# A change to a kernel

A Trainium2 kernel in raw Bass. Each change is traced through the code before it is run; then its result is given, and at the end why.

## The inputs

From the reference program:

~~~python
kernel_name = 'mk_decoder_postln_d1_seqx_r8_3276b5'
~~~

The reference program's inputs, by name, type and shape:

~~~text
x: float32 [8, 128, 128]
ctx_1024: float32 [8, 77, 128]
L0_attn_w_qkv: float32 [128, 384]
L0_attn_b_qkv: float32 [384]
L0_attn_w_out: float32 [128, 128]
L0_attn_b_out: float32 [128]
L0_xattn_Wq: float32 [128, 128]
L0_xattn_bq: float32 [128]
L0_xattn_Wk: float32 [128, 128]
L0_xattn_bk: float32 [128]
L0_xattn_Wv: float32 [128, 128]
L0_xattn_bv: float32 [128]
L0_xattn_Wo: float32 [128, 128]
L0_xattn_bo: float32 [128]
L0_ffn_gate_w: float32 [128, 8]
L0_ffn_w1: float32 [8, 128, 512]
L0_ffn_b1: float32 [8, 512]
L0_ffn_w2: float32 [8, 512, 128]
L0_ffn_b2: float32 [8, 128]
~~~

## The kernel

This version passes the check below. Parts that the changes do not touch are left out, as marked.

~~~python
from contextlib import ExitStack
import concourse.bass as bass
from concourse import mybir
F32 = mybir.dt.float32
I32 = mybir.dt.int32
U32 = mybir.dt.uint32
BF16 = mybir.dt.bfloat16
ACT = mybir.ActivationFunctionType
ALU = mybir.AluOpType
AX = mybir.AxisListType
P = 128
B, S, D = 8, 128, 128
H, HD = 16, 8
G, J = 4, 4
Q = 32
NQ = S // Q
W = 16
SK = 77
# ... lines 19 to 32 left out
def build(nc, t, out, slots):
    with ExitStack() as ctx:
        def sb(name, shape, dt=F32):
            return ctx.enter_context(nc.sbuf_tensor(name, shape, dt))
        def sem(name):
            return ctx.enter_context(nc.semaphore(name))
        ps = ctx.enter_context(nc.psum_tensor("ps", [P, 8, 512], F32))
        bank = lambda i: ps[:, i, :]
        BACK, FEAT, AV, OUT = 4, 5, 6, 7
        PLACE, SPARE = 0, 2
        UNITS = 2 * B
        ident = sb("ident", [P, P])
        ones = sb("ones", [P, P])
        same_row = sb("same_row", [P, Q])
        twice_bf = sb("twice_bf", [P, 2 * Q], BF16)
        s_twice_bf = sem("s_twice_bf")
# ... lines 49 to 62 left out
        s_wide = sem("s_wide")
        before = sb("before", [P, P], BF16)
# ... lines 65 to 69 left out
        head_mask = sb("head_mask", [P, J])
# ... lines 71 to 75 left out
        s_same_row = sem("s_same_row")
# ... lines 77 to 84 left out
        s_vx_zero = sem("s_vx_zero")
        s_v_zero = sem("s_v_zero")
        s_v_ones = sem("s_v_ones")
        s_pads = sem("s_pads")
        s_head_mask = sem("s_head_mask")
        w_qkv = sb("w_qkv", [D, 3 * D])
        w_out = sb("w_out", [D, D])
        w_cross = sb("w_cross", [D, 4, D])
        w_cross_t = sb("w_cross_t", [D, 4, D])
        bias_cols = sb("bias_cols", [P, 6])
# ... lines 95 to 103 left out
        s_small = sem("s_small")
        s_w_cross = sem("s_w_cross")
        s_w_late = sem("s_w_late")
        s_b2_all = sem("s_b2_all")
        s_wt_ps = sem("s_wt_ps")
        s_wt_sb = sem("s_wt_sb")
        s_b1_sb = sem("s_b1_sb")
        qx = sb("qx", [P, B, NQ, J, Q])
        qn = sb("qn", [P, B, S])
        kn = sb("kn", [P, B, S])
        kn_x = sb("kn_x", [P, B, SK + 3])
        v_sb = sb("v_sb", [S, B, J, W, G])
        vx = sb("vx", [P, B, NQ, J, W, G])
# ... lines 117 to 119 left out
        mx = sb("mx", [P, 2, 2, NQ])
# ... lines 121 to 128 left out
        def attention(name, n_keys, scale, masked, at):
            c = Chain()
            c.n_keys, c.scale, c.masked, c.at = n_keys, scale, masked, at
            c.q_bias = sb("q_bias_" + name, [P, 1])
            c.s_q_bias = sem(name + "_q_bias")
            c.s_out_bias = sem(name + "_out_bias")
            c.s_x_bo = sem(name + "_x_bo")
            c.s_q_ps = sem(name + "_q_ps")
            c.s_k_ps = sem(name + "_k_ps")
            c.s_v_ps = sem(name + "_v_ps")
            c.s_qn = sem(name + "_qn")
            c.s_qx_dve = sem(name + "_qx_dve")
            c.s_qx_pool = sem(name + "_qx_pool")
            c.s_kn = sem(name + "_kn")
            c.s_v_sb = sem(name + "_v_sb")
# ... lines 144 to 149 left out
        xt = sb("xt", [D, B, S])
# ... lines 151 to 155 left out
        cross = attention("cross", SK, HD ** -0.5, False, 1)
        self_.kn, cross.kn = kn, kn_x
        self_.kv_t, cross.kv_t = xt, context_t
        self_.w = (w_qkv[:, 0:D], w_qkv[:, D:2 * D], w_qkv[:, 2 * D:], w_out[:])
        cross.w = tuple(w_cross_t[:, i, :] for i in range(4))
        self_.to, cross.to = x1, x2
        chains = (self_, cross)
# ... lines 163 to 168 stand in the diff
        s_prob = sem("s_prob")
        s_pt = sem("s_pt")
        s_av_ps = sem("s_av_ps")
        s_av = sem("s_av")
# ... lines 173 to 186 left out
        cross.windows = tuple((SK * a, 0, SK) for a in range(NQ))
        self_.prob, cross.prob = prob, prob_x
        self_.sums = ((1, 2, 3, 0), (4, 2, 3, 32), (0, 2, 2, 0), (7, 2, 2, 64))
        self_.key_blocks = (1, 2, 0, 3)
        cross.sums = tuple((i, 3, NQ, 0) for i in range(3))
        cross.key_blocks = (0, 1, 2)
        self_.loads_v, cross.loads_v = ((0, 32), (1, 32), (2, 32), (3, 32)), ((0, 32), (1, 32), (2, SK - 64))
        s_x = [sem(f"s_x{half}") for half in range(2)]
        s_context = sem("s_context")
# ... lines 196 to 222 left out
        vx_flat = vx[:].rearrange("p b c j w g -> p (b c j w g)")
# ... lines 224 to 236 left out
        BATCHES = ((0, 4), (4, 6), (6, 8))
# ... lines 238 to 277 left out
        s_out = sem("s_out")
        s_xin = [sem(f"s_xin{j}") for j in range(NB)]
        s_xin_t = sem("s_xin_t")
        ROWS = B // 2
# ... lines 282 to 290 stand in the diff
        PAIRS = 2 * NCH
        def expert(packed, j):
            return (packed[j // PACK] // E ** (j % PACK)) % E
        block = ctx.enter_context(nc.Block())
        @block.sync
        def _(sp):
            for half in range(2):
                sp.dma_start(x0[:, halves(half), :], t["x"][halves(half)].rearrange("b s d -> s b d")).then_inc(s_x[half], 16)
# ... lines 299 to 306 stand in the diff
            for i, n in enumerate(("Wq", "Wk", "Wv", "Wo")):
                sp.dma_start(w_cross[:, i, :], t["L0_xattn_" + n]).then_inc(s_w_cross, 16)
            for i, v in ((2, t["L0_xattn_bq"]), (3, t["L0_xattn_bk"]), (5, t["L0_xattn_bv"])):
                sp.dma_start(bias_cols[:, i:i + 1], col(v)).then_inc(s_w_late, 16)
            sp.dma_start(bias_rows[:, 1, :], row(t["L0_xattn_bo"])).then_inc(s_w_late, 16)
            sp.dma_start(b1_rows[:], t["L0_ffn_b1"].rearrange("e (c p) -> (e c) p", p=P)).then_inc(s_w_late, 16)
            sp.dma_start(gate_w[:], t["L0_ffn_gate_w"]).then_inc(s_w_late, 16)
            def spread_values(c, half, heads):
                sp.wait_ge(c.s_v_sb, half + 1)
                if not c.masked:
                    sp.wait_ge(s_av_ps, (half + 1) * B)
                for j in heads:
# ... lines 319 to 324 stand in the diff
            def load_w2(first, after):
                sp.wait_ge(s_av_ps, after)
                sp.dma_start(w2_all[:, first:first + 2], t["L0_ffn_w2"][first:first + 2].rearrange("e (c p) d -> p e c d", p=P)).then_inc(s_w2_all, 16)
            load_w2(0, 4)
            load_w2(2, 6)
            spread_values(cross, 0, range(J))
            load_w2(4, 11)
            load_w2(6, 13)
            spread_values(cross, 1, range(J))
            sp.wait_ge(s_pad, 2)
            parts = slots.rearrange("(p n) r -> p (n r)", p=P)
            pads = pad[:].rearrange("p a r -> p (a r)")
            for first in range(0, SLOTS // P, PACK):
                end = min(first + PACK, SLOTS // P)
                sp.wait_ge(s_av_ps, UNITS + 2 + first // PACK)
                sp.dma_start(parts[:, first * RW:end * RW], pads[:, 0:(end - first) * RW]).then_inc(s_prefilled, 16)
            sp.wait_ge(s_av_ps, 2 * UNITS)
            sp.dma_start(w1_all, t["L0_ffn_w1"].rearrange("e d f -> d e f")).then_inc(s_w1_all, 16)
            sp.wait_ge(s_first_row, 1)
            row_of_block = lambda j: sp.value_load(first_row[0:1, j:j + 1], min_val=0, max_val=SLOTS - P)
            ahead = [row_of_block(j) for j in range(3)]
            for s_batch, (first, end) in zip(s_sorted, BATCHES):
                sp.wait_ge(s_batch, 16 * (end - first))
            for j in range(NB):
                row = ahead[j] if j < len(ahead) else row_of_block(j)
                sp.dma_start(xin[:, j, :], slots[bass.ds(row, P), :]).then_inc(s_xin[j], 16)
        @block.gpsimd
        def _(pool):
            g = nc.gpsimd
            g.memset(ones[:], 1.0).then_inc(s_ones, 1)
            g.iota(row_i[:], pattern=[[1, Q]], base=0, channel_multiplier=0).then_inc(s_iota, 1)
            pool.wait_ge(s_ones, 1)
            g.affine_select(out=ident[:], in_=ones[:], compare_op=ALU.is_equal, fill=0.0, base=0,
                            pattern=[[-1, P]], channel_multiplier=1).then_inc(s_ident, 1)
            for a, (at, _, n) in enumerate(self_.windows):
                last = g.iota(rel_i[:, at:at + n], pattern=[[1, n]], base=-Q if a else 0, channel_multiplier=0)
            last.then_inc(s_iota, 1)
# ... lines 362 to 370 stand in the diff
            g.memset(pad[:, :, 0:TOKEN], 0.0).then_inc(s_pad, 1)
            g.iota(pad[:, :, TOKEN:RW].bitcast(I32), pattern=[[0, PACK], [0, 1]], base=NO_TOKEN, channel_multiplier=0).then_inc(s_pad, 1)
            g.memset(prob_x[:], 0.0).then_inc(s_pads, 1)
            g.iota(sizes_i[:], pattern=[[P, B]], base=0, channel_multiplier=0).then_inc(s_sort_half, 1)
# ... lines 375 to 377 left out
            g.iota(starts_i[:], pattern=[[P, 16]], base=0, channel_multiplier=0).then_inc(s_bases, 1)
            for d in range(PACK):
                last = g.memset(weights[:, d:d + 1], float(E ** d))
# ... lines 381 to 388 stand in the diff
            g.tensor_copy(sizes[:], sizes_i[:]).then_inc(s_sort, 1)
            g.tensor_copy(blocks[:], blocks_i[:]).then_inc(s_sort, 1)
            g.affine_select(out=up_to[:], in_=up_to[:], compare_op=ALU.is_ge, fill=0.0, base=0,
# ... lines 392 to 395 left out
            def residual():
                pool.wait_ge(self_.s_out_bias, 1)
                g.tensor_tensor(x_bo[:], x0[:], out_bias[:, 0, :].unsqueeze(1).broadcast_to([S, B, D]), ALU.add).then_inc(self_.s_x_bo, 1)
            def residual_pair(k):
                pool.wait_ge(cross.s_out_bias, 1)
                pool.wait_ge(s_normed, k + 1)
                g.tensor_tensor(x_bo[:, of_pair(k), :], x1[:, of_pair(k), :], out_bias[:, 1, :].unsqueeze(1).broadcast_to([S, CH, D]),
                                ALU.add).then_inc(cross.s_x_bo, 1)
            def power(n):
# ... lines 405 to 415 stand in the diff
                    last = g.tensor_scalar(qx[:, of_pair(k), :, j, :].rearrange("p b a y -> p (b a) y"),
# ... lines 417 to 428 stand in the diff
                first, end = BATCHES[i]
                if i == 0:
                    pool.wait_ge(s_prefilled, 16 * -(-(SLOTS // P) // PACK))
                    pool.wait_ge(s_token, 1)
                pool.wait_ge(s_normed, NCH + end // CH)
                pool.wait_ge(s_routed, 2 * i + 2)
                for b in range(first, end):
# ... lines 436 to 457 left out
            pool.wait_ge(s_out, 16 * NB)
        @block.tensor
        def _(pe):
# ... lines 461 to 472 stand in the diff
            def scores(m):
                c, n = chains[m // UNITS], m % UNITS
# ... lines 475 to 483 stand in the diff
                    if n == 0:
                        pe.wait_ge(c.s_kn, 2)
                rows = [slice(Q * (2 * half + i), Q * (2 * half + i) + Q) for i in range(2)]
                to = [bank(pair(m) + i) for i in range(2)]
                if c.masked:
                    for i in range(2):
                        for h in range(2):
                            mm(to[i][64 * h:64 * h + 64, 0:320], twice_bf[rows[i], :], band[rows[i], :], start=True, stop=False,
                               tile_position=(rows[i].start, 64 * h), skip_group_check=True)
                for a, (at, key, size) in enumerate(c.windows):
                    for i in range(2):
                        for h in range(2):
                            last = mm(to[i][64 * h:64 * h + 64, at:at + size], qx[rows[i], b, a, 2 * h:2 * h + 2, :].rearrange("p j y -> p (j y)"),
                                      c.kn[rows[i], b, key:key + size], start=not c.masked, stop=not c.masked or a == NQ - 1,
                                      tile_position=(rows[i].start, 64 * h), skip_group_check=True)
                last.then_inc(s_scores, 1)
            def values(m):
# ... lines 501 to 509 stand in the diff
                if u == 0 and m >= 2:
                    pe.wait_ge(s_av, m // 2)
                size = 10 if c.masked else 3 * NQ
                blocks_of = pt[:, n % 4, 0:2 * size * Q].rearrange("p (g k y) -> p g k y", g=2, y=Q)
                for k, (i, (first, step, number, query)) in enumerate(zip(c.key_blocks, c.sums)):
                    for h in range(2):
                        o = bank(AV)[64 * h:64 * h + 64, u * S + query:u * S + query + number * Q]
                        last = mm(o, vx[:, b, i, :, :, 2 * u + h].rearrange("p j w -> p (j w)"), blocks_of[:, h, first:first + step * (number - 1) + 1:step, :],
                                  start=k == 0, stop=k == len(c.sums) - 1, tile_position=(0, 64 * h), skip_group_check=True)
                last.then_inc(s_av_ps, 1)
            def filler(b, n):
                for _ in range(n):
                    mm(bank(b), ones_bf[:], wide[:], start=True, stop=True)
            def back(n):
                if n == 0:
                    pe.wait_ge(cross.s_kn, 2)
                for i in range(CH):
                    pe.wait_ge(s_av, CH * n + i + 1)
                    for u in range(2):
                        at = i * 2 * S + u * S
                        last = tr(bank(BACK)[:, at:at + S], av_all[:, CH * (n % NCH) + i, u, :], ident[:])
                last.then_inc(s_back, 1)
            def features(n):
                pe.wait_ge(s_att, n + 1)
                for i in range(CH):
                    last = tr(bank(BACK)[:, i * S:(i + 1) * S], att[:, CH * (n % NCH) + i, :], ident[:])
                last.then_inc(s_att_t_ps, 1)
            def project_out(n):
                c, k = chains[n // NCH], n % NCH
                pe.wait_ge(c.s_x_bo, 1 if c.masked else k + 1)
                if n == 0:
                    pe.wait_ge(cross.s_v_sb, 1)
                mm(bank(OUT)[:, 0:CH * D], ident[:], x_bo[:, of_pair(k), :].rearrange("p b d -> p (b d)"), start=True, stop=False)
                pe.wait_ge(s_att_t, n + 1)
                for i in range(CH):
                    last = mm(bank(OUT)[:, i * D:(i + 1) * D], att_t[:, CH * k + i, :], c.w[3], start=False, stop=i == CH - 1)
                last.then_inc(s_out_ps, 1)
            def normed_features(n):
                c, k = chains[n // NCH], n % NCH
                pe.wait_ge(s_normed, n + 1)
                if n == 0:
                    pe.wait_ge(cross.s_v_sb, 2)
                elif n <= NCH:
                    pe.wait_ge(cross.s_qn, n)
                for i in range(CH):
                    last = tr(bank(FEAT)[:, i * S:(i + 1) * S], c.to[:, CH * k + i, :], ident[:])
                last.then_inc(s_feat_ps, 1)
            def next_queries(k):
                pe.wait_ge(s_feat, k + 1)
                mm(bank(FEAT)[:, CH * S:2 * CH * S], cross.w[0], xt[:, of_pair(k), :], start=True, stop=True).then_inc(cross.s_q_ps, 1)
            def gate(k):
                pe.wait_ge(s_feat, NCH + k + 1)
                for b in range(CH * k, CH * k + CH):
                    last = mm(bank(FEAT)[:, 2 * S + b * E:2 * S + (b + 1) * E], x2_t[:, b, :], gate_w[:], start=True, stop=True)
                last.then_inc(s_logits_ps, 1)
            def context_features():
                for half in range(2):
                    for i in range(ROWS):
                        last = tr(bank(BACK + half)[:, i * 96:i * 96 + SK], context[:, ROWS * half + i, :], ident[0:SK, 0:SK])
                    if half == 0:
                        last = tr(bank(BACK)[:, ROWS * 96:ROWS * 96 + E * FC], b1_rows[:], ident[0:E * FC, 0:E * FC])
                    last.then_inc(s_context_t_ps, 1)
            def keep_clock(b, n):
# ... lines 573 to 579 stand in the diff
                for i in range(ROWS):
# ... lines 581 to 619 stand in the diff
                    pe.wait_ge(s_prob, 2 * UNITS - 1)
                more = 1 if end == B else 0
                for back in range(1, end + more):
                    last = mm(bank(PLACE)[:, first * E:(end + more) * E], ones_bf[:], flat(B + first - back, B + end + more - back),
                              start=back == 1, stop=back == end + more - 1)
                    if back == 1:
                        mm(bank(PLACE)[:, first * E:end * E], before[:], flat(B + first, B + end), start=False, stop=False)
                last.then_inc(s_place_ps, 1)
            for m in range(2 * UNITS + 6):
# ... lines 629 to 642 stand in the diff
                    normed_features(n - 1)
                if n >= 0 and n < PAIRS and part == 1:
                    features(n)
                if n >= 1 and part == 1:
# ... lines 647 to 653 stand in the diff
                if m == 2 * UNITS - 1:
                    places(0)
                if m == 2 * UNITS + 2:
                    places(1)
                if m >= 2 * UNITS:
                    filler(SPARE, LAST_STEPS[m - 2 * UNITS])
            places(2)
            filler(SPARE, 6)
            def features_of_block(j):
# ... lines 663 to 665 left out
                tr(bank(6 + j % 2)[:, 0:P], xin[:, j, 0:D], ident[:]).then_inc(s_xin_t_ps, 1)
            def up(j, slot):
                pe.wait_ge(s_cur, j + 1)
                pe.wait_ge(s_xin_t, j + 1)
                for c in range(FC):
                    last = mm(bank(2 * slot + c // 2)[:, c % 2 * P:(c % 2 + 1) * P], w1_cur[:, slot, c * P:(c + 1) * P],
# ... lines 672 to 674 left out
            def down(j, slot, first=False):
                e = expert(packed, j)
                if not first:
                    pe.wait_ge(s_gated, j - 1)
                for c in range(FC):
                    if c % 2 == 0:
                        pe.wait_ge(s_hid, 2 * j + c // 2 + 1)
                    last = mm(bank(4 + slot)[:, 0:D], hid[:, slot, c, :], w2_all[:, bass.ds(e, 1), c, :].rearrange("p a n -> p (a n)"),
# ... lines 683 to 687 left out
            filler(SPARE, 6)
            pe.wait_ge(s_sorted[-1], 16 * CH)
            filler(SPARE, 6)
# ... lines 691 to 693 left out
            for j in range(1, NB):
                if j + 1 < NB:
                    features_of_block(j + 1)
                up(j, j % 2)
                down(j - 1, (j - 1) % 2, first=j <= 2)
            down(NB - 1, 0)
        @block.scalar
# ... lines 701 to 706 stand in the diff
                    act.wait_ge(self_.s_q_bias, 1)
                nc.scalar.activation(qn[:, halves(half), :].rearrange("p b s -> p (b s)"), bank(from_bank), ACT.Identity,
                                     bias=self_.q_bias[:], scale=self_.scale).then_inc(self_.s_qn, 1)
            def next_queries(k):
                act.wait_ge(cross.s_q_ps, k + 1)
                if k == 0:
# ... lines 713 to 718 stand in the diff
                    act.wait_ge(s_v_ones, 1)
                if not c.masked:
                    act.wait_ge(self_.s_vx[half], 16 * (J - 1 + half) * len(self_.loads_v))
# ... lines 722 to 731 stand in the diff
                for i in range(2):
                    for a, (at, _, size) in enumerate(c.windows):
                        o = c.prob[:, n % 2, i, at:at + size] if c.masked else c.prob[:, n % 2, i, a, 0:size]
                        last = nc.scalar.activation(o, bank(pair(m) + i)[:, at:at + size], ACT.Exp, bias=mx[:, m % 2, i, a:a + 1])
                last.then_inc(s_prob, 1)
            def read_values(b):
                act.wait_ge(s_av_ps, 2 * b + 2)
                copy(av_all[:, b % B].rearrange("p u s -> p (u s)"), bank(AV)[:, 0:2 * S]).then_inc(s_av, 1)
            def att_features(n):
                act.wait_ge(s_att_t_ps, n + 1)
                copy(att_t[:, of_pair(n % NCH), :].rearrange("p b s -> p (b s)"), bank(BACK)[:, 0:CH * S]).then_inc(s_att_t, 1)
            def normed_features(n):
                act.wait_ge(s_feat_ps, n + 1)
                to = xt if n < NCH else x2_t
                copy(to[:, of_pair(n % NCH), :].rearrange("p b s -> p (b s)"), bank(FEAT)[:, 0:CH * S]).then_inc(s_feat, 1)
            def exps_of_shifts(i):
                tiles = slice(*BATCHES[i])
                act.wait_ge(s_shifted, i + 1)
                nc.scalar.activation(exps[:, tiles, :], shifted[:, tiles, :], ACT.Exp).then_inc(s_exps, 1)
            def context_columns(half):
                act.wait_ge(s_context_t_ps, half + 1)
                copy(context_t[:, halves(half), 0:SK],
                     bank(BACK + half)[:, 0:ROWS * 96].rearrange("p (b s) -> p b s", s=96)[:, :, 0:SK]).then_inc(s_context_t, 1)
                if half == 0:
                    copy(b1_t[:], bank(BACK)[:, ROWS * 96:ROWS * 96 + E * FC]).then_inc(s_b1_sb, 1)
# ... lines 757 to 774 stand in the diff
                if m == 5:
                    values(cross, 0, OUT)
                    values(cross, 1, FEAT)
                if m >= 2 and m % 2 == 0 and m <= 2 * UNITS:
# ... lines 779 to 785 left out
                if m == 2 * UNITS - 1:
                    exps_of_shifts(0)
                if m == 2 * UNITS + 1:
# ... lines 789 to 791 left out
            def block_features(j):
                act.wait_ge(s_xin_t_ps, j + 1)
                copy(xin_t[:, j, :], bank(6 + j % 2)[:, 0:P]).then_inc(s_xin_t, 1)
# ... lines 795 to 808 left out
        def _(dve):
            v = nc.vector
            def query_bias(c):
                v.tensor_scalar(c.q_bias[:], bias_cols[:, 2 * c.at:2 * c.at + 1], c.scale, None, ALU.mult).then_inc(c.s_q_bias, 1)
            def keys(c, half, from_bank):
                dve.wait_ge(c.s_k_ps, half + 1)
# ... lines 815 to 825 stand in the diff
                dve.wait_ge(s_bias_ps, 2)
                v.tensor_tensor(out_bias[:, c.at, :], bank(OUT)[:, c.at * D:c.at * D + D], bias_rows[:, c.at, :], ALU.add).then_inc(c.s_out_bias, 1)
            def maxima(m):
                c = chains[m // UNITS]
# ... lines 830 to 832 left out
                if c.masked:
                    v.tensor_reduce(to[:, :, 1:3], both[:, :, 64:256].rearrange("p g (a k) -> p g a k", a=2), AX.X, ALU.max, negate=True)
                    v.tensor_reduce(to[:, :, 0:4:3], both.rearrange("p g (a k) -> p g a k", a=2)[:, :, :, 0:64], AX.X, ALU.max, negate=True).then_inc(s_mx, 1)
                else:
                    v.tensor_reduce(to, both[:, :, 0:NQ * SK].rearrange("p g (a k) -> p g a k", a=NQ), AX.X, ALU.max, negate=True).then_inc(s_mx, 1)
            def keys_first(m):
                c, n = chains[m // UNITS], m % UNITS
# ... lines 840 to 842 left out
                size = 2 * 320 if c.masked else 2 * NQ * 96
                of = c.prob[:, n % 2].rearrange("p g k -> p (g k)") if c.masked else c.prob[:, n % 2].rearrange("p g a k -> p (g a k)")
                v.transpose(pt[:, n % 4, 0:size], of).then_inc(s_pt, 1)
            def normalise(n):
                dve.wait_ge(s_back, n + 1)
                r = of_pair(n % NCH)
                back = bank(BACK).rearrange("p (b h w) -> p b h w", b=CH, w=W)
                v.reciprocal(rden[:, r, :].unsqueeze(3), back[:, :, :, HD:HD + 1]).then_inc(s_rden, 1)
                dve.wait_ge(s_rden, n + 1)
                v.tensor_tensor(att[:, r, :].rearrange("p b (h d) -> p b h d", d=HD), back[:, :, :, 0:HD],
                                rden[:, r, :].unsqueeze(3).broadcast_to([S, CH, H, HD]), ALU.mult).then_inc(s_att, 1)
            def layer_stats(n):
                dve.wait_ge(s_out_ps, n + 1)
                seqs = range(CH * (n % NCH), CH * (n % NCH) + CH)
                for i, b in enumerate(seqs):
                    last = v.bn_stats(stats[:, b, :], bank(OUT)[:, i * D:(i + 1) * D])
                last.then_inc(s_stats, 1)
                dve.wait_ge(s_stats, n + 1)
                for b in seqs:
# ... lines 862 to 864 left out
                r = of_pair(n % NCH)
                v.tensor_scalar(var_eps[:, r].unsqueeze(2), mv[:, r, 1:2], EPS, None, ALU.add).then_inc(s_var_eps, 1)
# ... lines 867 to 873 left out
            def choose(i):
# ... lines 875 to 878 left out
                dve.wait_ge(s_logits_ps, BATCHES[i][1] // CH)
# ... lines 880 to 885 left out
                v.scalar_tensor_tensor(ranked[:, tiles, :], shifted[:, tiles, :], 0.0, rank[:].unsqueeze(1).broadcast_to([P, n, E]),
                                       ALU.is_equal, ALU.mult).then_inc(s_ranked, 1)
# ... lines 888 to 891 left out
            def slots_of(i):
# ... lines 893 to 897 left out
                v.tensor_tensor(place[:, tiles, :], bank(PLACE)[:, 0:B * E].rearrange("p (b e) -> p b e", e=E)[:, tiles, :],
                                bases[:].unsqueeze(1).broadcast_to([P, n, E]), ALU.add).then_inc(s_placed, 1)
                dve.wait_ge(s_placed, i + 1)
                v.tensor_tensor(place[:, tiles, :], place[:, tiles, :], chosen[:, B + BATCHES[i][0]:B + BATCHES[i][1], :], ALU.mult).then_inc(s_mine, 1)
# ... lines 902 to 906 left out
                v.reciprocal(x2_rows[:, tiles, GATE:TOKEN], sum_exps[:, tiles].unsqueeze(2)).then_inc(s_routed, 1)
                dve.wait_ge(s_slot_f, i + 1)
                v.tensor_copy(slot_of[:, tiles], slot_f[:, tiles]).then_inc(s_routed, 1)
            def block_table():
                each_block = lambda a: a[0:1, :].unsqueeze(1).broadcast_to([1, 16, E])
                totals = bank(PLACE)[0:1, B * E:(B + 1) * E]
                v.tensor_tensor(reaches[:], totals.unsqueeze(2).broadcast_to([1, E, B]), sizes[0:1, :].unsqueeze(1).broadcast_to([1, E, B]),
# ... lines 914 to 917 left out
                v.tensor_tensor(below[:], up_to[:], n_blocks[0:1, :].unsqueeze(1).broadcast_to([1, E, E]), ALU.mult).then_inc(s_below, 1)
                v.tensor_scalar(gaps[:], n_blocks[:], -float(P), float(CAPACITY), ALU.mult, ALU.add).then_inc(s_gaps, 1)
# ... lines 920 to 922 left out
                v.tensor_tensor(ended[:], blocks[0:1, :].unsqueeze(2).broadcast_to([1, 16, E]), each_block(end_block), ALU.is_ge).then_inc(s_ended, 1)
                dve.wait_ge(s_ended, 1)
                dve.wait_ge(s_gaps, 1)
                v.tensor_tensor(skipped[:], ended[:], each_block(gaps), ALU.mult).then_inc(s_skipped, 1)
# ... lines 927 to 930 left out
                v.scalar_tensor_tensor(digits[:], n_ended[:].rearrange("p (a d) -> p a d", a=2), float(E - 1),
                                       weights[:].unsqueeze(1).broadcast_to([1, 2, PACK]), ALU.min, ALU.mult).then_inc(s_digits, 1)
# ... lines 933 to 936 left out
                dve.wait_ge(s_packs_f, 1)
                v.tensor_copy(packs[:], packs_f[:]).then_inc(s_packs, 1)
            v.memset(v_sb[:], 0.0).then_inc(s_v_zero, 1)
# ... lines 940 to 946 stand in the diff
            dve.wait_ge(s_same_row, 1)
            dve.wait_ge(s_const, 2)
            v.tensor_tensor(row_hot[:], same_row[:], row_f[:], ALU.mult).then_inc(s_row_of, 1)
# ... lines 950 to 952 left out
            v.tensor_scalar(rel[:], rel[:], row_of[:], None, ALU.subtract).then_inc(s_row_of, 1)
            dve.wait_ge(s_row_of, 3)
            v.tensor_tensor(rel[:], rel[:], rel[:], ALU.mult).then_inc(s_row_of, 1)
# ... lines 956 to 979 stand in the diff
                if n >= 0 and part == 0:
                    normalise(n)
                if n >= 0 and part == 2:
                    layer_stats(n)
                if m == 2 * UNITS - 2:
                    choose(0)
                if m == 2 * UNITS - 1:
                    slots_of(0)
                if m == 2 * UNITS:
                    choose(1)
                if m == 2 * UNITS + 2:
# ... lines 991 to 1001 left out
            def add_b2(j):
                dve.wait_ge(s_xin_t_ps, j + 1)
                v.scalar_tensor_tensor(xin[:, j, 0:D], row(b2_all[:, bass.ds(expert(packed, j), 1), :]), xin[:, j, GATE:TOKEN],
                                       xin[:, j, 0:D], ALU.mult, ALU.add).then_inc(s_plus_b2, 1)
            def block_out(j, slot, loads, first=False):
# ... lines 1007 to 1009 left out
                if not first:
# ... lines 1011 to 1015 left out
                if not first:
# ... lines 1017 to 1021 left out
                v.scalar_tensor_tensor(gated[:, slot, :], bank(4 + slot)[:, 0:D], xin[:, j, GATE:TOKEN], xin[:, j, 0:D],
                                       ALU.mult, ALU.add).then_inc(s_gated, 1)
# ... lines 1024 to 1030 left out
            def normalise_block(j, slot):
                dve.wait_ge(s_fin_rstd, j + 1)
                v.tensor_scalar(normed[:, j, :], gated[:, slot, :], mv[:, slot, 0:1],
                                rstd[:, slot:slot + 1], ALU.subtract, ALU.mult).then_inc(s_fin, 1)
# ... lines 1035 to 1069 left out
~~~

## The check

Each version is built for the chip and then run in the instruction-level simulator with its race detector on. The run must end, and the outputs must be finite and agree with the reference within bounds. A version can fail by a data race, a semaphore race, a deadlock, NaN or inf, wrong values, a read of memory that it has not written, or a refusal by the build. The simulator fills memory that was never written with NaN and refuses most reads of bytes that still belong to an earlier tile.

## Change 1, to the kernel above

~~~diff
--- before.py
+++ after.py
@@ -163,6 +163,10 @@
         s_xt_ps = sem("s_xt_ps")
         s_xt = [sem(f"s_xt{half}") for half in range(2)]
         s_vx_last = sem("s_vx_last")
+        s_vx_ones = sem("s_vx_ones")
+        s_vx_ps = sem("s_vx_ps")
+        s_vx_first = sem("s_vx_first")
+        s_qk_bias = sem("s_qk_bias")
         s_bias_ps = sem("s_bias_ps")
         s_scores = sem("s_scores")
         s_mx = sem("s_mx")
@@ -282,9 +286,10 @@
         CH = 2
         NCH = B // CH
         def spread_head(c, queue, half, j, s):
+            seqs = slice(CH, ROWS) if c.masked and half == 0 else halves(half)
             for i, n in c.loads_v:
-                queue.dma_start(vx[Q * j:Q * j + n, halves(half), i, j, :, :],
-                                v_sb[Q * i:Q * i + n, halves(half), j, :, :]).then_inc(s, 16)
+                queue.dma_start(vx[Q * j:Q * j + n, seqs, i, j, :, :],
+                                v_sb[Q * i:Q * i + n, seqs, j, :, :]).then_inc(s, 16)
         halves = lambda half: slice(ROWS * half, ROWS * half + ROWS)
         pair = lambda n: 2 * (n % 2)
         of_pair = lambda k: slice(CH * k, CH * k + CH)
@@ -299,8 +304,7 @@
             b_qkv = t["L0_attn_b_qkv"]
             col = lambda v: v.rearrange("(p a) -> p a", a=1)
             row = lambda v: v.rearrange("(a d) -> a d", a=1).broadcast_to([P, D])
-            for i, v in ((0, b_qkv[0:D]), (1, b_qkv[D:2 * D]), (4, b_qkv[2 * D:])):
-                sp.dma_start(bias_cols[:, i:i + 1], col(v)).then_inc(s_small, 16)
+            sp.dma_start(bias_cols[:, 4:5], col(b_qkv[2 * D:])).then_inc(s_small, 16)
             sp.dma_start(bias_rows[:, 0, :], row(t["L0_attn_b_out"])).then_inc(s_small, 16)
             sp.dma_start(w_out[:], t["L0_attn_w_out"]).then_inc(s_small, 16)
             sp.dma_start(context[:], t["ctx_1024"].rearrange("b s d -> s b d")).then_inc(s_context, 16)
@@ -319,6 +323,7 @@
                     spread_head(c, sp, half, j, c.s_vx[half])
             sp.wait_ge(s_vx_zero, 2)
             spread_values(self_, 0, range(J - 1))
+            sp.wait_ge(s_vx_zero, 3)
             spread_values(self_, 1, range(J))
             sp.dma_start(b2_all[:].rearrange("p e d -> p (e d)"),
                          t["L0_ffn_b2"].rearrange("(a e) d -> a (e d)", a=1).broadcast_to([P, E * D])).then_inc(s_b2_all, 16)
@@ -362,9 +367,31 @@
             pool.wait_ge(s_iota, 2)
             g.tensor_copy(row_f[:], row_i[:]).then_inc(s_const, 1)
             g.tensor_copy(rel[:], rel_i[:]).then_inc(s_const, 1)
-            g.memset(vx_flat[:, 0:4096], 0.0).then_inc(s_vx_zero, 1)
+            zero_of = lambda seqs: vx[:, seqs].rearrange("p b c j w g -> p (b c j w g)")
+            g.memset(zero_of(slice(0, CH)), 0.0).then_inc(s_vx_zero, 1)
+            pool.wait_ge(s_vx_zero, 1)
+            for j in range(J):
+                g.memset(vx[Q * j:Q * j + Q, 0:CH, :, j, HD:HD + 1, :].rearrange("p b c w g -> p (b c) (w g)"), 1.0).then_inc(s_vx_ones, 1)
+            pool.wait_ge(s_vx_ones, J)
+            pool.wait_ge(s_same_row, 1)
+            g.tensor_copy(twice_bf[:].rearrange("p (h y) -> p h y", h=2), same_row[:].unsqueeze(1).broadcast_to([P, 2, Q])).then_inc(s_twice_bf, 1)
+            g.memset(zero_of(slice(CH, ROWS)), 0.0).then_inc(s_vx_zero, 1)
+            def queries(k):
+                pool.wait_ge(self_.s_qn, k // 2 + 1)
+                g.tensor_scalar(qx[:, of_pair(k), :, J - 1, :].rearrange("p b a y -> p (b a) y"),
+                                qn[:, of_pair(k), :].rearrange("p b (a y) -> p (b a) y", y=Q),
+                                head_mask[:, J - 1:J], 1.0, ALU.mult, ALU.mult).then_inc(self_.s_qx_pool, 1)
+            pool.wait_ge(s_head_mask, 1)
+            queries(0)
+            queries(1)
+            g.memset(zero_of(slice(ROWS, B)), 0.0).then_inc(s_vx_zero, 1)
+            pool.wait_ge(s_vx_zero, 2)
+            pool.wait_ge(self_.s_v_sb, 1)
+            spread_head(self_, g, 0, J - 1, s_vx_last)
             g.memset(ones_bf[:], 1.0).then_inc(s_sort_half, 1)
             g.memset(wide[:], 1.0).then_inc(s_wide, 1)
+            queries(2)
+            queries(3)
             g.memset(neg_half[:], -0.5).then_inc(s_neg_half, 1)
             g.iota(rank_i[:], pattern=[[-1, E]], base=E, channel_multiplier=0).then_inc(s_rank_i, 1)
             g.iota(x2_rows[:, :, TOKEN:RW].bitcast(I32), pattern=[[S, B], [0, 1]], base=0, channel_multiplier=1).then_inc(s_token, 1)
@@ -381,8 +408,6 @@
             last.then_inc(s_bases, 1)
             pool.wait_ge(s_rank_i, 1)
             g.tensor_copy(rank[:], rank_i[:]).then_inc(s_rank, 1)
-            pool.wait_ge(s_same_row, 1)
-            g.tensor_copy(twice_bf[:].rearrange("p (h y) -> p h y", h=2), same_row[:].unsqueeze(1).broadcast_to([P, 2, Q])).then_inc(s_twice_bf, 1)
             pool.wait_ge(s_sort_half, 4)
             g.affine_select(out=before[:], in_=ones_bf[:], compare_op=ALU.is_ge, fill=0.0, base=-1,
                             pattern=[[1, P]], channel_multiplier=-1).then_inc(s_sort, 1)
@@ -405,11 +430,6 @@
                 pool.wait_ge(s_var_eps, n + 1)
                 r = of_pair(n % NCH)
                 g.tensor_tensor(rstd[:, r], var_eps[:, r], neg_half[:, 0:CH], ALU.pow).then_inc(s_rstd, 1)
-            def queries(half):
-                pool.wait_ge(self_.s_qn, half + 1)
-                g.tensor_scalar(qx[:, halves(half), :, J - 1, :].rearrange("p b a y -> p (b a) y"),
-                                qn[:, halves(half), :].rearrange("p b (a y) -> p (b a) y", y=Q),
-                                head_mask[:, J - 1:J], 1.0, ALU.mult, ALU.mult).then_inc(self_.s_qx_pool, 1)
             def queries_pair(k):
                 pool.wait_ge(cross.s_qn, k + 1)
                 for j in range(J):
@@ -417,12 +437,6 @@
                                            qn[:, of_pair(k), :].rearrange("p b (a y) -> p (b a) y", y=Q),
                                            head_mask[:, j:j + 1], 1.0, ALU.mult, ALU.mult)
                 last.then_inc(cross.s_qx_pool, 1)
-            pool.wait_ge(s_head_mask, 1)
-            queries(0)
-            pool.wait_ge(s_vx_zero, 2)
-            pool.wait_ge(self_.s_v_sb, 1)
-            spread_head(self_, g, 0, J - 1, s_vx_last)
-            queries(1)
             pool.wait_ge(s_pt, 2)
             residual()
             def sort_tiles(i):
@@ -461,12 +475,21 @@
             mm, tr = nc.tensor.matmul, nc.tensor.transpose
             def project(w, x_t, half, n, to_bank, s):
                 mm(bank(to_bank)[:, 0:ROWS * n], w, x_t[:, halves(half), 0:n], start=True, stop=True).then_inc(s, 1)
-            def project_values(c, half, to_bank):
-                by_rows = c.w[2].rearrange("p (g j d) -> p j d g", g=G, j=J)
-                for i in range(ROWS):
-                    last = mm(bank(to_bank)[0:c.n_keys, i * D:(i + 1) * D], c.kv_t[:, ROWS * half + i, 0:c.n_keys], by_rows,
+            self_rows = w_qkv[:, 2 * D:].rearrange("p (g j d) -> p j d g", g=G, j=J)
+            def project_values(c, first, number, to_bank):
+                by_rows = self_rows if c.masked else c.w[2]
+                for i in range(number):
+                    last = mm(bank(to_bank)[0:c.n_keys, i * D:(i + 1) * D], c.kv_t[:, first + i, 0:c.n_keys], by_rows,
                               start=True, stop=True)
                 last.then_inc(c.s_v_ps, 1)
+            def project_first_values(to_bank):
+                for b in range(CH):
+                    for i in range(NQ):
+                        at = (b * NQ + i) * HD * G
+                        for j in range(J):
+                            last = mm(bank(to_bank)[Q * j:Q * j + Q, at:at + HD * G], xt[:, b, Q * i:Q * i + Q], self_rows[:, j],
+                                      start=True, stop=True, tile_position=(0, Q * j), skip_group_check=True)
+                last.then_inc(s_vx_ps, 1)
             def value_bias(c):
                 mm(bank(OUT)[:, c.at * D:c.at * D + D], bias_cols[:, 4 + c.at:5 + c.at].broadcast_to([P, P]), c.w[3],
                    start=True, stop=True).then_inc(s_bias_ps, 1)
@@ -475,9 +498,9 @@
                 b, half = divmod(n, 2)
                 if m >= 2:
                     pe.wait_ge(s_prob, m - 1)
-                if c.masked and n in (0, 2 * ROWS):
-                    pe.wait_ge(c.s_qx_dve, b // ROWS + 1)
-                    pe.wait_ge(c.s_qx_pool, b // ROWS + 1)
+                if c.masked and n % (2 * CH) == 0:
+                    pe.wait_ge(c.s_qx_dve, b // CH + 1)
+                    pe.wait_ge(c.s_qx_pool, b // CH + 1)
                     pe.wait_ge(c.s_kn, b // ROWS + 1)
                 if not c.masked and n % (2 * CH) == 0:
                     pe.wait_ge(c.s_qx_pool, b // CH + 1)
@@ -501,9 +524,11 @@
                 c, n = chains[m // UNITS], m % UNITS
                 b, u = divmod(n, 2)
                 pe.wait_ge(s_pt, m + 1)
-                if n == 0:
+                if m == 0:
+                    pe.wait_ge(s_vx_first, J)
+                if n == (2 * CH if c.masked else 0):
                     pe.wait_ge(c.s_vx[0], 16 * (J - 1 if c.masked else J) * len(c.loads_v))
-                if m == 0:
+                if m == 2 * CH:
                     pe.wait_ge(s_vx_last, 16 * len(c.loads_v))
                 if n == 2 * ROWS:
                     pe.wait_ge(c.s_vx[1], 16 * J * len(c.loads_v))
@@ -573,7 +598,7 @@
                 for _ in range(n):
                     mm(bank(b)[:, 0:P], ones[:], ones[:], start=True, stop=True)
             pe.wait_ge(s_ones, 1)
-            keep_clock(7, 9)
+            keep_clock(7, 7)
             pe.wait_ge(s_ident, 1)
             for half in range(2):
                 pe.wait_ge(s_x[half], 16)
@@ -581,39 +606,32 @@
                     last = tr(bank(half)[:, i * S:(i + 1) * S], x0[:, ROWS * half + i, :], ident[:])
                 last.then_inc(s_xt_ps, 1)
             pe.wait_ge(s_w_qkv, 16)
-            for half in range(2):
-                pe.wait_ge(s_xt[half], 1)
-                if half == 0:
-                    project_values(self_, 0, AV)
-                project(self_.w[0], xt, half, S, 2 + 2 * half, self_.s_q_ps)
-                project(self_.w[1], xt, half, S, 3 + 2 * half, self_.s_k_ps)
-            pe.wait_ge(s_w_cross, 64)
-            for i in range(4):
-                last = tr(bank(OUT)[:, i * D:(i + 1) * D], w_cross[:, i, :], ident[:])
-            last.then_inc(s_wt_ps, 1)
+            pe.wait_ge(s_xt[0], 1)
+            project(self_.w[0], xt, 0, S, 2, self_.s_q_ps)
+            project(self_.w[1], xt, 0, S, 3, self_.s_k_ps)
+            project_first_values(AV)
+            project_values(self_, CH, ROWS - CH, OUT)
             pe.wait_ge(s_band, 1)
             pe.wait_ge(s_twice_bf, 1)
-            pe.wait_ge(s_small, 16 * 5)
+            pe.wait_ge(s_xt[1], 1)
             scores(0)
             scores(1)
-            pe.wait_ge(self_.s_v_sb, 1)
-            project_values(self_, 1, AV)
-            pe.wait_ge(s_wt_sb, 1)
-            pe.wait_ge(s_w_late, 16 * 6)
-            for c in chains:
-                value_bias(c)
-            pe.wait_ge(self_.s_qn, 2)
-            pe.wait_ge(self_.s_kn, 2)
-            pe.wait_ge(s_context, 16)
-            context_features()
-            pe.wait_ge(cross.s_out_bias, 1)
-            pe.wait_ge(s_wide, 1)
-            filler(OUT, 2)
-            pe.wait_ge(self_.s_v_sb, 2)
+            project(self_.w[0], xt, 1, S, 4, self_.s_q_ps)
+            project(self_.w[1], xt, 1, S, 5, self_.s_k_ps)
+            pe.wait_ge(s_vx_first, J)
+            project_values(self_, ROWS, ROWS, AV)
+            def cross_weights():
+                pe.wait_ge(s_w_cross, 64)
+                pe.wait_ge(self_.s_v_sb, 1)
+                for i in range(4):
+                    last = tr(bank(OUT)[:, i * D:(i + 1) * D], w_cross[:, i, :], ident[:])
+                last.then_inc(s_wt_ps, 1)
             LAST_STEPS = (3, 1, 5, 4, 1, 0)
             def places(i):
                 first, end = BATCHES[i]
                 flat = lambda f, e: chosen[:, f:e, :].rearrange("p b e -> p (b e)")
+                if i == 0:
+                    pe.wait_ge(s_wide, 1)
                 pe.wait_ge(s_chosen, i + 2)
                 if i == 0:
                     pe.wait_ge(s_sort, 6)
@@ -629,14 +647,27 @@
                 n, part = (m - 4) // 4, m % 4
                 if m + 2 < 2 * UNITS:
                     scores(m + 2)
+                if m == 0:
+                    cross_weights()
+                    pe.wait_ge(self_.s_v_sb, 2)
+                if m == 1:
+                    pe.wait_ge(self_.s_qn, 2)
+                    pe.wait_ge(self_.s_kn, 2)
+                    pe.wait_ge(s_context, 16)
+                    pe.wait_ge(s_w_late, 16 * 6)
+                    context_features()
+                    pe.wait_ge(s_wt_sb, 1)
+                    pe.wait_ge(s_small, 16 * 3)
+                    for c in chains:
+                        value_bias(c)
                 if m == 2:
                     pe.wait_ge(s_context_t, 2)
                     for half in range(2):
                         project(cross.w[1], context_t, half, SK, BACK + half, cross.s_k_ps)
                 if m == 4:
                     pe.wait_ge(cross.s_kn, 2)
-                    project_values(cross, 0, OUT)
-                    project_values(cross, 1, FEAT)
+                    project_values(cross, 0, ROWS, OUT)
+                    project_values(cross, ROWS, ROWS, FEAT)
                 if n >= 0 and n < PAIRS and part == 0:
                     back(n)
                 if n >= 1 and part == 0:
@@ -647,7 +678,10 @@
                     next_queries(n - 1) if n <= NCH else gate(n - 1 - NCH)
                 if n >= 0 and n < PAIRS and part == 2:
                     project_out(n)
-                if m < 4:
+                if m in (2, 3):
+                    if m == 2:
+                        pe.wait_ge(cross.s_out_bias, 1)
+                        pe.wait_ge(s_wide, 1)
                     filler(OUT, 1)
                 if m < 2 * UNITS:
                     values(m)
@@ -701,6 +735,8 @@
         def _(act):
             copy = lambda o, i: nc.scalar.activation(o, i, ACT.Copy)
             act.dma_start(w_qkv[:], t["L0_attn_w_qkv"]).then_inc(s_w_qkv, 16)
+            for i in range(2):
+                act.dma_start(bias_cols[:, i:i + 1], t["L0_attn_b_qkv"][i * D:(i + 1) * D].rearrange("(p a) -> p a", a=1)).then_inc(s_qk_bias, 16)
             def queries(half, from_bank):
                 act.wait_ge(self_.s_q_ps, half + 1)
                 if half == 0:
@@ -713,6 +749,13 @@
                     act.wait_ge(cross.s_q_bias, 1)
                 nc.scalar.activation(qn[:, of_pair(k), :].rearrange("p b s -> p (b s)"), bank(FEAT)[:, CH * S:2 * CH * S], ACT.Identity,
                                      bias=cross.q_bias[:], scale=cross.scale).then_inc(cross.s_qn, 1)
+            def first_values(from_bank):
+                act.wait_ge(s_vx_ps, 1)
+                act.wait_ge(s_vx_ones, J)
+                by_block = bank(from_bank)[:, 0:CH * NQ * HD * G].rearrange("p (n m) -> p n m", m=HD * G)
+                for j in range(J):
+                    rows = slice(Q * j, Q * j + Q)
+                    copy(vx[rows, 0:CH, :, j, 0:HD, :].rearrange("p b c d g -> p (b c) (d g)"), by_block[rows]).then_inc(s_vx_first, 1)
             def values(c, half, from_bank):
                 act.wait_ge(c.s_v_ps, half + 1)
                 if half == 0 and c.masked:
@@ -722,10 +765,13 @@
                     if half == 0:
                         act.wait_ge(s_vx_last, 16 * len(self_.loads_v))
                 n = c.n_keys
-                copy(v_sb[0:n, halves(half), :, 0:HD, :].rearrange("p b j d g -> p (b j) (d g)"),
-                     bank(from_bank)[0:n, :].rearrange("p (n m) -> p n m", m=HD * G)).then_inc(c.s_v_sb, 1)
+                seqs = slice(CH, ROWS) if c.masked and half == 0 else halves(half)
+                copy(v_sb[0:n, seqs, :, 0:HD, :].rearrange("p b j d g -> p (b j) (d g)"),
+                     bank(from_bank)[0:n, 0:(seqs.stop - seqs.start) * D].rearrange("p (n m) -> p n m", m=HD * G)).then_inc(c.s_v_sb, 1)
             def exponentials(m):
                 c, n = chains[m // UNITS], m % UNITS
+                if m == UNITS:
+                    act.wait_ge(s_pads, 1)
                 act.wait_ge(s_mx, m + 1)
                 if m >= 2:
                     act.wait_ge(s_pt, m - 1)
@@ -757,18 +803,22 @@
             for half in range(2):
                 act.wait_ge(s_xt_ps, half + 1)
                 copy(xt[:, halves(half), :].rearrange("p b s -> p (b s)"), bank(half)).then_inc(s_xt[half], 1)
-            values(self_, 0, AV)
             queries(0, 2)
-            queries(1, 4)
-            act.wait_ge(s_wt_ps, 1)
-            copy(w_cross_t[:].rearrange("p a d -> p (a d)"), bank(OUT)).then_inc(s_wt_sb, 1)
-            act.wait_ge(s_pads, 1)
+            first_values(AV)
+            values(self_, 0, OUT)
+            def cross_weights():
+                act.wait_ge(s_wt_ps, 1)
+                copy(w_cross_t[:, 0:2, :].rearrange("p a d -> p (a d)"), bank(OUT)[:, 0:2 * D])
+                copy(w_cross_t[:, 2, :].rearrange("p (j d g) -> p g j d", j=J, g=G), bank(OUT)[:, 2 * D:3 * D].rearrange("p (g j d) -> p g j d", g=G, j=J))
+                copy(w_cross_t[:, 3, :], bank(OUT)[:, 3 * D:4 * D]).then_inc(s_wt_sb, 1)
             for m in range(2 * UNITS + 6):
                 n, part = (m - 4) // 4, m % 4
                 if m < 2 * UNITS:
                     exponentials(m)
                 if m == 0:
                     values(self_, 1, AV)
+                    queries(1, 4)
+                    cross_weights()
                 if m == 1:
                     for half in range(2):
                         context_columns(half)
@@ -815,11 +865,11 @@
                 n = c.n_keys
                 v.tensor_scalar(c.kn[:, halves(half), 0:n], bank(from_bank)[:, 0:ROWS * n].rearrange("p (b s) -> p b s", b=ROWS),
                                 bias_cols[:, 2 * c.at + 1:2 * c.at + 2], None, ALU.add).then_inc(c.s_kn, 1)
-            def queries(half):
-                dve.wait_ge(self_.s_qn, half + 1)
+            def queries(k):
+                dve.wait_ge(self_.s_qn, k // 2 + 1)
                 for j in range(J - 1):
-                    last = v.tensor_scalar(qx[:, halves(half), :, j, :].rearrange("p b a y -> p (b a) y"),
-                                           qn[:, halves(half), :].rearrange("p b (a y) -> p (b a) y", y=Q),
+                    last = v.tensor_scalar(qx[:, of_pair(k), :, j, :].rearrange("p b a y -> p (b a) y"),
+                                           qn[:, of_pair(k), :].rearrange("p b (a y) -> p (b a) y", y=Q),
                                            head_mask[:, j:j + 1], None, ALU.mult)
                 last.then_inc(self_.s_qx_dve, 1)
             def output_bias(c):
@@ -940,7 +990,6 @@
             v.memset(chosen[:, 0:B, :], 0.0).then_inc(s_chosen, 1)
             dve.wait_ge(s_v_zero, 1)
             v.memset(v_sb[:, :, :, HD:HD + 1, :], 1.0).then_inc(s_v_ones, 1)
-            v.memset(vx_flat[:, 4096:8192], 0.0).then_inc(s_vx_zero, 1)
             dve.wait_ge(s_ident, 1)
             v.tensor_reduce(same_row[:], ident[:].rearrange("p (q y) -> p y q", y=Q), AX.X, ALU.add).then_inc(s_same_row, 1)
             v.tensor_reduce(head_mask[:], ident[:].rearrange("p (q j d) -> p j q d", q=4, d=HD), AX.XY, ALU.add).then_inc(s_head_mask, 1)
@@ -956,24 +1005,29 @@
             dve.wait_ge(s_row_of, 4)
             v.tensor_scalar(band[:], rel[:], float(BAND * BAND), MASKED, ALU.is_gt, ALU.mult).then_inc(s_band, 1)
             dve.wait_ge(s_head_mask, 1)
-            dve.wait_ge(s_small, 16 * 5)
+            dve.wait_ge(s_qk_bias, 16 * 2)
             query_bias(self_)
             keys(self_, 0, 3)
             queries(0)
             maxima(0)
-            keys(self_, 1, 5)
+            queries(1)
             maxima(1)
-            for c in chains:
-                output_bias(c)
-            query_bias(cross)
             for m in range(2 * UNITS + 4):
                 n, part = (m - 4) // 4, m % 4
                 if m < 2 * UNITS:
                     keys_first(m)
                 if m + 2 < 2 * UNITS:
                     maxima(m + 2)
+                if m == 0:
+                    keys(self_, 1, 5)
                 if m == 1:
-                    queries(1)
+                    dve.wait_ge(s_small, 16 * 3)
+                    for c in chains:
+                        output_bias(c)
+                    query_bias(cross)
+                    queries(2)
+                if m == 3:
+                    queries(3)
                 if m == 2:
                     for half in range(2):
                         keys(cross, half, BACK + half)
~~~

### Trace

1. Hunks in order.
 - Four new semaphores: s_vx_ones, s_vx_ps, s_vx_first, s_qk_bias.
 - spread_head: the self chain's half 0 covers only sequences 2:4 of vx and v_sb.
 - SP: the q and k bias columns leave, so s_small has three DMAs. A wait s_vx_zero >= 3 precedes half 1.
 - Pool: three memsets zero vx 0:2, 2:4 and 4:8. Ones go into vx 0:2. twice_bf comes earlier, queries go by pair, and the Pool spread moves up.
 - PE: project_values takes first/number. project_first_values writes bank 6 (AV). Scores wait per pair, values has new waits, the prologue is reordered, and cross_weights, context_features and value_bias move into the loop.
 - Act: loads two bias columns; first_values is new; values covers 2:4 in half 0; the s_pads wait moves to m == 16; w_cross_t is copied in three pieces.
 - DVE: the vx memset goes, queries go by pair, and keys half 1, output_bias and the cross query_bias move into the loop.

2. First values, indices. Output row 32j+y, column (b*4+i)*32, comes from `xt[:, b, Q * i:Q * i + Q]` and `self_rows[:, j]`, a [128, 8, 4] view. First trip b=0, i=0: columns 0:32; last b=1, i=3: 224:256. All lie within one bank. The old spread put v_sb[32i+y, b, j] at vx[32j+y, b, i, j], which is the same element. Copy j reads `by_block[rows]`, [32, 8, 32], into vx[rows, 0:2, :, j, 0:8, :]. There b and c merge (1024 = 4*256) and d and g merge, so the shapes agree. Does start=True in one quadrant spoil another result? By the Trainium skill's PSUM page, first_mm clears bits, not data, and no sum here has a second term. Column tiles start at 0/32/64/96, matching the output partitions.

3. Who fills the rest of vx 0:2? The skill's GPSIMD page warns that consecutive Pool instructions do not order the cores; `pool.wait_ge(s_vx_zero, 1)` stands between the zeros and the ones. Row 8 gets 1.0 as in v_sb, and other rows and heads stay zero. Act then waits `s_vx_ones, J`, hence after both memsets. PE reads at m = 0 behind `pe.wait_ge(s_vx_first, J)`, four increments by one engine. Every byte has a writer.

4. Sequences 2:4 and 4:8. SP waits s_vx_zero 2, then 3, and all three increments are Pool's. Pool's own head-3 spread waits 2 and self s_v_sb 1. PE values at m = 4 (b = 2) waits s_vx[0] at 16*3*4 = 192 and s_vx_last at 64. At m = 8 it waits s_vx[1] at 256. The DMA counts are unchanged, as four blocks per head still issue. For cross, n == 0 waits 16*4*3 = 192 on its own semaphore, and its spread covers 0:4 after s_av_ps >= 8, so vx 0:2 is not overwritten under a self read.

5. Bank 7 in the prologue: keep_clock, then project_values(self_, 2, 2, OUT), columns 0:256. Act reads [128, 8, 32] into v_sb 2:4. At m = 0 the cross-weight transposes overwrite bank 7 behind `pe.wait_ge(self_.s_v_sb, 1)`. At m = 1 value_bias waits s_wt_sb; at m = 2 filler waits cross.s_out_bias 1; at m = 4 come the cross values. No filler touches bank 7 at m = 0 or 1, because the condition is now `m in (2, 3)`.

6. Bank 6: project_values(self_, 4, 4, AV) waits s_vx_first 4, so act has read the first values. values(0) overwrites behind the added `pe.wait_ge(self_.s_v_sb, 2)`.

7. Banks 0 to 5. scores(0) takes banks 0 and 1 after s_xt[0] and s_xt[1]. scores(1) takes 2 and 3, which held q and k of half 0; scores(0) already waited s_qx_dve 1 (after s_qn 1) and s_kn 1, so both readers finished. Half 1 goes to 4 and 5. context_features overwrites them at m = 1 behind s_qn 2 and s_kn 2.

8. Pair counts. Scores n = 0, 4, 8, 12 wait qx counts 1, 2, 3, 4 on both semaphores, and s_kn 1, 1, 2, 2. DVE runs queries 0 and 1 before its loop, 2 at m = 1, 3 at m = 3. PE needs them in its trips m = 2, 6 and 10. Pool supplies four too. Each queries(k) waits s_qn k//2 + 1, that is 1, 1, 2, 2.

9. Does a cycle arise? Pool queries(0) waits on act, which waits on q_bias from DVE. DVE needs s_const, s_ident and s_qk_bias, all issued earlier than those waits. first_values needs vx_ones, incremented before Pool's queries(0). Act in m = 0: exponentials(0) needs scores(0) and maxima(0), both before the loops. values half 1 needs PE work done before its loop, then cross_weights waits s_wt_ps. PE in m = 0: scores(2) needs s_prob 1, then it transposes before waiting s_v_sb 2. values(0) needs s_pt 1, from keys_first(0). DVE in m = 0: maxima(2) needs scores(2), and keys half 1 is already computed. In m = 1 PE's scores(3) waits s_prob 2, reached after act's m = 0 work; value_bias then feeds DVE's output_bias; act's context_columns follows PE's transposes. Pool's queries(2) needs s_qn 2, which needs no later Pool instruction. No cycle appears.

10. Removed waits. s_small totals 48: column 4, bias_rows 0 and w_out; PE and DVE wait 16*3. s_qk_bias totals 32 and DVE waits 32, ahead of q_bias and keys. bias_rows 1 and cross columns 2 and 3 come by s_w_late; PE waits 96 before value_bias and DVE waits s_bias_ps 2, so that order carries over. s_wide now precedes the m = 2 filler, and the memset stands before Pool's queries(2). s_pads is awaited at m = 16, the first write of prob_x, and DVE's reads follow s_prob.

11. Could the permuted cross weight give wrong values? The copy sets w_cross_t[2] at (j d g) from (g j d); project_values uses c.w[2] plainly for cross, so columns come out j, d, g as formerly. value_bias uses w[3] only. The increment sits on the third copy; the Trainium skill calls ScalarE strict FIFO, so the earlier two are not overtaken. Both operands have three free dims.

12. Early reuse of qn: cross next_queries(0) falls in n = 1, m 8 to 11, and PE has waited s_qx counts of 3 by m = 6, so readers of pair 0 are done. Later k lag likewise. Parts of these functions are left out and are not guessed at.

13. Weighing. No fault follows from the printed lines. The riskiest new access is PE's read of vx 0:2 written directly by act over Pool's memsets; `pe.wait_ge(s_vx_first, J)` with act's `act.wait_ge(s_vx_ones, J)` closes it. The forecast is a pass, with residual doubt over left-out lines and the 32-column tiles.

Verdict before the run: it passes the check (chance of passing: 85 in 100).

### Result

The version passed the check. It also gave the right result on a Trainium2 chip.

## Why change 1 passed

A near version failed with a data race:

~~~text
RaceCondition: Single-core race (core 0)
WRITE(vx) without proper synchronization with prior op WRITE(vx) which is Pool instruction #21, but this WRITE is only synchronized with Pool instructions through #19. The current op is SDMA packets on SWDGE queue 0 (qPoolDynamic) engines 0,1,2,3,4,5,6,7,8,9,10,11,12,13,14,15 (#0 on engine 0).
Prior Instruction I-394 :  PL Memset out=[dt.float32@vx_set+2048:[[8192, 128], [1, 2048]]] mode=Const constant=0  update:S[s_vx_zero]++1
[cut]
~~~

From that version to this one:

~~~diff
--- before.py
+++ after.py
@@ -386,4 +386,5 @@
             queries(1)
             g.memset(zero_of(slice(ROWS, B)), 0.0).then_inc(s_vx_zero, 1)
+            pool.wait_ge(s_vx_zero, 2)
             pool.wait_ge(self_.s_v_sb, 1)
             spread_head(self_, g, 0, J - 1, s_vx_last)
~~~

The weak place is Pool's head-3 spread. `spread_head(self_, g, 0, J - 1, s_vx_last)` writes vx sequences 2:4 by DMA, over bytes that Pool's own `g.memset(zero_of(slice(CH, ROWS)), 0.0)` zeroed earlier. The rule comes from the message, which asks for synchronization with that memset although both come from the Pool queue. The GPSIMD page agrees: completion gates only what waits on the semaphore.

The near version lacks `pool.wait_ge(s_vx_zero, 2)`. Its only wait directly ahead, `pool.wait_ge(self_.s_v_sb, 1)`, comes through act. Act's `first_values` had waited for `s_vx_ones`, J, whose last increment precedes the `twice_bf` copy and this memset. Pool's own earlier `pool.wait_ge(s_vx_ones, J)` covers the same increments and no more. Likely that is why the order reached Pool #19 and not #21. The message names the memset: offset 2048, length 2048. One sequence is 4*4*16*4 = 1024 elements, so that is sequences 2:4.

Count 2 covers the memsets of 0:2 and 2:4. The 4:8 memset need not be awaited here, since this spread leaves those sequences alone; SP waits 3 before half 1. In the kernel before the change the same wait stood ahead of the spread in the block that moved. Whether the near version would go wrong on the chip was not run.

The trace in hindsight. The forecast was right. Step 4 decided it: "Pool's own head-3 spread waits 2 and self s_v_sb 1", with a spread range of 2:4. It noted the wait but did not ask whether Pool's own program order would have sufficed, and step 13 named vx 0:2 as the riskiest access instead. The pass, with the right result on a chip, settles the doubt in step 13 about the 32-column tiles. Step 12 rested partly on functions that are left out, and said so.

To carry over. When a block that issues a DMA from the Pool queue is moved or its zeroing is split, check that a wait or an explicit drain covers the memset of the bytes that the DMA writes, even though Pool issued both.
